# A change to a kernel

A Trainium2 kernel in raw Bass. Each change is traced through the code before it is run; then its result is given, and at the end why.

## The inputs

From the reference program:

~~~python
kernel_name = 'mk_gnn_ffn_d4_gnn_r16_bab3b4'
~~~

The reference program's inputs, by name, type and shape:

~~~text
x: float32 [625, 512]
src: int32 [20000]
dst: int32 [20000]
edge_attr_4: float32 [20000, 4]
edge_attr_8: float32 [20000, 8]
L0_gnn_W1: float32 [512, 512]
L0_gnn_b1: float32 [512]
L0_gnn_W2: float32 [512, 512]
L0_gnn_b2: float32 [512]
L0_ffn_Ws: float32 [512, 8]
L0_ffn_bs: float32 [8]
L0_ffn_W1: float32 [8, 512, 128]
L0_ffn_b1: float32 [8, 128]
L0_ffn_W2: float32 [8, 128, 512]
L0_ffn_b2: float32 [8, 512]
L1_gnn_W_up0: float32 [128, 128]
L1_gnn_W_up1: float32 [128, 128]
L1_gnn_W_mlp1: float32 [8, 64]
L1_gnn_W_mlp2: float32 [64, 64]
L1_gnn_W_mlp3: float32 [64, 64]
L1_gnn_W_mlp4: float32 [64, 512]
L1_gnn_W_out0: float32 [256, 128]
L1_gnn_W_out1: float32 [256, 128]
L1_ffn_W1: float32 [128, 512]
L1_ffn_b1: float32 [128]
L1_ffn_W2: float32 [128, 128]
L1_ffn_b2: float32 [128]
L1_ffn_W3: float32 [512, 128]
L1_ffn_b3: float32 [512]
L2_gnn_W: float32 [512, 1024]
L2_gnn_b: float32 [512]
L2_ffn_W_ih: float32 [4, 2048, 512]
L2_ffn_W_hh: float32 [4, 2048, 512]
L2_ffn_b_ih: float32 [4, 2048]
L2_ffn_b_hh: float32 [4, 2048]
L2_ffn_W_sel: float32 [4, 1536]
L2_ffn_b_sel: float32 [4]
L3_gnn_W_l: float32 [512, 512]
L3_gnn_b_l: float32 [512]
L3_gnn_W_r: float32 [512, 512]
L3_gnn_gamma: float32 [512]
L3_gnn_beta: float32 [512]
L3_ffn_w_q: float32 [512, 512]
L3_ffn_keys: float32 [8, 256, 2, 32]
L3_ffn_weight_down_embed: float32 [4096, 512]
L3_ffn_weight_up_embed: float32 [4096, 512]
~~~

## The kernel

This version passes the check below. Parts that the changes do not touch are left out, as marked.

~~~python
from contextlib import ExitStack
import numpy as np
import concourse.bass as bass
from concourse import mybir
F32 = mybir.dt.float32
F16 = mybir.dt.float16
BF16 = mybir.dt.bfloat16
I32 = mybir.dt.int32
U32 = mybir.dt.uint32
ALU = mybir.AluOpType
ACT = mybir.ActivationFunctionType
X_AXIS = mybir.AxisListType.X
ds = bass.ds
N = 625
D = 512
NT, TN = 5, 125
KC = D // 128
E = 20000
TE = 125
ET = E // TE
UNIT = 2 * TE
# ... lines 22 to 28 stand in the diff
HALVES = ((0, 313), (313, 312))
BANK = 512
EXPERTS, EXPERT_F = 8, 128
MUL, HIDDEN, RADIAL = 128, 64, 8
SILU_2MOM = 1.679177
CELLS, GATES = 4, 4 * D
CELL_COLS = 2 * KC * GATES
PAIRS = CELLS * CELLS
# ... lines 37 to 80 left out
def stage_graph(nc, src_in, dst_in, dst_rows_in, iota, ident, ones, src_i, dst_f, adj, count, dis, rcount, bounds, more):
    RING = UT
    SETS = 3
    with ExitStack() as ctx:
# ... lines 85 to 102 left out
        best = sb("vote_best", [2 * GROUPS, 1], F32)
# ... lines 104 to 119 left out
        with nc.psum_tensor("ps_adj", [128, 8 * BANK], F32) as ps:
            with nc.Block() as block:
# ... lines 122 to 134 left out
                def _(v):
# ... lines 136 to 142 left out
                    v.sem_inc(ready, 1)
# ... lines 144 to 157 left out
                    v.sem_inc(ready, 1)
                    v.wait_ge(zeroed, 1)
                    link(nc.vector.tensor_reduce(best[:], ps[0:2 * GROUPS, VOTES * BANK:VOTES * BANK + UNITS], X_AXIS, ALU.max))
                    v.sem_inc(ready, 1)
# ... lines 162 to 168 left out
                    v.sem_inc(ready, 1)
                    for j in range(NT):
                        first, units = bound(v, j, 0, UNITS - 1), bound(v, GROUPS + j, 1, UNITS)
                        with v.Fori(0, units) as i:
                            unit = nc.s_assert_within(first + i, 0, UNITS - 1, skip_runtime_bounds_check_because="first + count is at most the number of units")
                            for r in range(RING):
                                v.wait_ge(used[j], i * RING + (r + 1))
                                nc.vector.tensor_scalar(hot_s[r][:], iota_h[0:TE, :], src_f[:, ds(unit * RING + r, 1)], None, ALU.is_equal).then_inc(hots[j], 1)
                                nc.vector.tensor_scalar(hot_d[r][:], iota_h[0:TE, j * TN:(j + 1) * TN], dst_f[:, ds(unit * RING + r, 1)], None, ALU.is_equal).then_inc(hots[j], 1)
# ... lines 178 to 182 left out
                    v.sem_inc(ready, 1)
# ... lines 184 to 189 left out
                def _(a):
                    a.wait_ge(ready, 4)
                    for j in range(NT):
# ... lines 193 to 195 left out
                        nc.scalar.copy(adj[:, 0:4, j * TN:(j + 1) * TN], ps[0:TN, at:at + 4 * TN].rearrange("p (s n) -> p s n", s=4)).then_inc(moved, 1)
                        nc.scalar.copy(adj[:, 4, j * TN:(j + 1) * TN], ps[0:TN, at + BANK:at + BANK + TN]).then_inc(moved, 1)
# ... lines 198 to 200 left out
                def _(pe):
                    pe.wait_ge(ready, 2)
                    nc.tensor.transpose(ps[0:2 * GROUPS, VOTES * BANK:VOTES * BANK + UNITS], votes[:], ident[0:UNITS, 0:UNITS]).then_inc(zeroed, 1)
# ... lines 204 to 231 left out
def stage_layernorm(nc, tag, ident, x, xn, xt=None, chunk=None, tiles=NT):
    chunk = chunk or (lambda c: slice(c * 128, (c + 1) * 128))
    with ExitStack() as ctx:
# ... lines 235 to 240 left out
        ps = [ctx.enter_context(nc.psum_tensor(f"{tag}_ps{b}", [128, BANK], F32)) for b in range(2)]
# ... lines 242 to 281 left out
def stage_aggregate(nc, tag, src, adj, out_t):
    with ExitStack() as ctx:
        ps = [ctx.enter_context(nc.psum_tensor(f"{tag}_ps{b}", [128, BANK], F32)) for b in range(4)]
# ... lines 285 to 309 left out
def stage_gcn_project(nc, tag, z_t, w, bias, dis, out, x):
    with ExitStack() as ctx:
        tmp = [ctx.enter_context(nc.sbuf_tensor(f"{tag}_tmp{b}", [TN, D], F32)) for b in range(2)]
        ps = [ctx.enter_context(nc.psum_tensor(f"{tag}_ps{b}", [128, BANK], F32)) for b in range(2)]
# ... lines 314 to 361 left out
def layer_experts(nc, x, ident, ones, ws, bs, w1, b1, w2, b2):
    with ExitStack() as ctx:
        def sb(name, shape, dt=F32):
            return ctx.enter_context(nc.sbuf_tensor(name, shape, dt))
        xn, xt = sb("moe_xn", [TN, NT, D]), sb("moe_xt", [128, KC, N])
# ... lines 367 to 377 left out
        S = {k: new_semaphore(nc, "moe_" + k) for k in ("step", "no_made", "lg_ready", "neg_ready", "exp_ready", "h_raw", "h_ready", "y_ready", "y_used", "g_turned", "g_moved")}
# ... lines 379 to 456 left out
def stage_edge_mlp(nc, feats_in, w1_in, w2_in, w3_in, h3_dram):
    CH = 500
    ROUNDS = E // CH // 4
    with ExitStack() as ctx:
# ... lines 461 to 466 left out
        ps = [[ctx.enter_context(nc.psum_tensor(f"mlp_ps{b}{l}", [128, BANK], F32)) for l in range(3)] for b in range(2)]
# ... lines 468 to 522 left out
def stage_up(nc, xt, up, up0_in, up1_in, up_dram):
    with ExitStack() as ctx:
        w0 = ctx.enter_context(nc.sbuf_tensor("up_w0", [MUL, MUL], F32))
        w1 = ctx.enter_context(nc.sbuf_tensor("up_w1", [MUL, MUL], F32))
        ps = [ctx.enter_context(nc.psum_tensor(f"up_ps{b}", [128, BANK], F32)) for b in range(NT)]
# ... lines 528 to 546 left out
def stage_jobs(nc, iota, bounds, table, first_table, first_count):
    ROW0 = NT
    with ExitStack() as ctx:
# ... lines 550 to 555 left out
        with nc.Block() as block:
            @block.vector
            def _(v):
                link = linker(v, step)
                first = lambda j: b[:, j:j + 1]
# ... lines 561 to 632 left out
def add_messages(nc, v, S, msg, acc, i, offset):
    v.wait_ge(S["acc"], i + 1)
    for b in range(2):
        part = msg[:, ds(offset + b * BANK, BANK)]
        last = nc.vector.tensor_tensor(part, acc[b][0:TN, :], part, ALU.add)
# ... lines 638 to 647 left out
    S = {k: new_semaphore(nc, f"{tag}_{k}") for k in ("tpw", "hot", "dot", "ws0", "out", "vec", "acc", "added", "idx", "seen", "cleared", "h3_in", "ready", "summed")}
    return S, [new_semaphore(nc, f"{tag}_snd_in{a}") for a in range(UT)]
def stage_first_messages(nc, up_dram, h3_dram, B, first_table, first_count, msg):
    S, snd_in = message_semaphores(nc, "fm")
# ... lines 652 to 694 left out
def stage_message_out(nc, tag, msg, wo0_in, wo1_in, ident, x, out, tiles):
    with ExitStack() as ctx:
# ... lines 697 to 704 left out
        with nc.Block() as block:
# ... lines 706 to 723 left out
            def _(a):
                for i, t in enumerate(tiles):
                    if i >= 2:
                        a.wait_ge(ready, i - 1)
                    for b in range(2):
                        k = 2 * i + b
                        a.wait_ge(turned, k + 1)
                        nc.scalar.copy(mt[i % 2][:, 4 * b:4 * b + 4, :], ps_t[k % 4][:, 0:4 * TN].rearrange("p (c n) -> p c n", c=4)).then_inc(moved, 1)
# ... lines 732 to 738 left out
def layer_tensor_product(nc, x, x_first, ident, src_in, dst_in, bounds, whh, msg, attrs_in, feats_in, up0_in, up1_in, w1_in, w2_in, w3_in, w4_in,
                         wo0_in, wo1_in, up_dram, h3_dram):
    at = [0]
    def spare(parts, cols, dt=F32):
# ... lines 743 to 746 left out
    for k, cols, dt in (("idx", 1, I32), ("snd", D, F32), ("hot", TN, F32), ("ws0", MUL, F32), ("dot", MUL, F32), ("m", 1024, F32)):
# ... lines 748 to 750 left out
    with ExitStack() as ctx:
# ... lines 752 to 754 left out
        xt = spare(128, 4 * N).rearrange("p (c n) -> p c n", c=4)
# ... lines 756 to 781 left out
def layer_ode(nc, x, x_first, ident, ones, B, src_msg, w1t_in, b1_in, w2t_in, b2_in, b2_row_in, w3_in, w3t_in, b3_in, b3_row_in, whh_in, whh):
# ... lines 783 to 785 left out
    UN = 4
    CHUNK = GATES // 2
    with ExitStack() as ctx:
# ... lines 789 to 793 left out
        xn, xt = sb("ode_xn", [TN, 1, D]), spare(top, KC * TN).rearrange("p (c n) -> p c n", c=KC)
# ... lines 795 to 808 left out
        part, psum_b = sb("ode_part", [128, 1]), sb("ode_p", [128, 1])
# ... lines 810 to 815 left out
        BUSY, BUSY_A, BUSY_B = 2, 384, 320
# ... lines 817 to 822 left out
        S = {k: new_semaphore(nc, "ode_" + k) for k in ("step", "made", "b3_wide", "ps", "ps_z0", "setup", "a", "b", "wa", "wu", "wz", "zb", "p", "s", "out", "outused")}
# ... lines 824 to 875 left out
        def quarters(ps, w, col, start, stop):
            for j in range(4):
                m = nc.tensor.matmul(ps[32 * j:32 * j + 32, 0:1], w[:, 32 * j:32 * j + 32], col, start=start, stop=stop, skip_group_check=True)
            return m
        def busy(cols, rounds=BUSY):
            for _ in range(rounds):
                for j in range(4):
                    nc.tensor.matmul(ps_busy[32 * j:32 * j + 32, 0:cols], busy_w[:, 32 * j:32 * j + 32], busy_x[:, 0:cols], start=True, stop=True, skip_group_check=True)
# ... lines 884 to 886 left out
        def sum_piece(a, b, third):
            lo_col, hi_col = THIRDS[third]
            for lo, hi in NODE_QUARTERS:
                m = nc.tensor.matmul(acc[b][lo:hi, lo_col:hi_col], B["hot"][a][:, lo:hi], B["m"][a][:, b * BANK + lo_col:b * BANK + hi_col],
                                     start=(a == 0 and third == 0), stop=(a == UT - 1), skip_group_check=True)
            if (b, third) == (1, 2):
                m.then_inc(M["acc" if a else "summed"], 1)
        def weight_piece(a, third):
            lo_col, hi_col = THIRDS[third]
            for lo, hi in EDGE_QUARTERS:
                m = nc.tensor.matmul(ps_w[a][lo:hi, lo_col:hi_col], B["h3"][:, a * TE + lo:a * TE + hi], B["w4"][:, lo_col:hi_col],
                                     start=True, stop=True, skip_group_check=True)
# ... lines 899 to 908 stand in the diff
                weight_piece(0, n - 18)
            else:
                busy(cols + MORE)
        def job_gap(pe, i, r, s):
            if (r, s) == (0, 1):
                pe.wait_ge(M["vec"], i * UT + 2)
                pe.sem_inc(M["ready"], 1)
                busy(EVENT_GAP, 1)
            elif (r, s) == (2, 1):
                pe.wait_ge(M["vec"], i * UT + (UT + 1))
                pe.sem_inc(M["ready"], 1)
                busy(EVENT_GAP, 1)
            elif (r, s) == (2, 2):
                pe.wait_ge(M["h3_in"], i * 16 + 32)
                pe.sem_inc(M["ready"], 1)
                busy(EVENT_GAP, 1)
            elif (r, s) == (3, 2):
                pe.wait_ge(M["added"], i + 2)
                pe.sem_inc(M["ready"], 1)
                busy(EVENT_GAP, 1)
            else:
                busy(BANK, 1)
        def steps_tensor(pe, i, fill, gap):
            for r in range(UN):
                k = i * (4 * UN) + 4 * r
                b = b_col[r]
                for s in range(4):
                    fill(6 * r + (0, 2, 3, 4)[s], BUSY_A)
                    pe.wait_ge(S["a"], k + (s + 1))
                    quarters(ps_a, w2t, a_col[:], False, True).then_inc(S["wa"], 1)
                    if s == 0:
                        pe.wait_ge(S["zb"], i * (2 * UN) + (2 * r + 1))
                        quarters(ps_u, ident, zh[:], True, False)
                        fill(6 * r + 1, BUSY_B)
                    elif s == 1:
                        quarters(ps_u, ident, zh[:], True, False)
                        pe.wait_ge(S["zb"], i * (2 * UN) + (2 * r + 2))
                        quarters(ps_z, m0_parts, ones16[:], False, False)
                        quarters(ps_z, mt_sixth, b[:, 0:1], False, False)
                        gap(r, s)
                    elif s == 2:
                        quarters(ps_u, ident, zf[:], True, False)
                        quarters(ps_z, mt_third, b[:, 1:2], False, False)
                        gap(r, s)
                    else:
                        quarters(ps_z, mt_third, b[:, 2:3], False, False)
                        fill(6 * r + 5, BUSY_B)
                    pe.wait_ge(S["b"], k + (s + 1))
                    if s < 3:
                        quarters(ps_u, mt_full if s == 2 else mt_half, b[:, s:s + 1], False, True).then_inc(S["wu"], 1)
                    else:
                        quarters(ps_z, mt_sixth, b[:, 3:4], False, True).then_inc(S["wz"], 1)
                    quarters(ps_a, b2_parts, ones16[:], True, False)
# ... lines 962 to 976 left out
        def step_sum(v, i, r):
            b = b_col[r]
            v.wait_ge(S["b"], i * (4 * UN) + (4 * r + 4))
            nc.vector.scalar_tensor_tensor(part[:], b[:, 1:2], 2.0, b[:, 0:1], ALU.mult, ALU.add).then_inc(S["s"], 1)
            v.wait_ge(S["s"], i * UN + (r + 1))
            nc.vector.scalar_tensor_tensor(psum_b[:], b[:, 2:3], 2.0, part[:], ALU.mult, ALU.add).then_inc(S["p"], 1)
            v.wait_ge(S["p"], i * UN + (r + 1))
            nc.vector.tensor_tensor(sums[:, ds(i * UN + (r + 1), 1)], psum_b[:], b[:, 3:4], ALU.add).then_inc(S["out"], 1)
        with nc.Block() as block:
            @block.sync
            def _(sp):
                with sp.Fori(0, SHADOW + 1) as i:
                    tile = table_load(sp, table, 0, i, ET - UT)
                    sp.wait_ge(M["tpw"], i * UT + UT)
                    sp.dma_start(B["h3"][0:HIDDEN, :], h3_dram[:, ds(tile * TE, UNIT)]).then_inc(M["h3_in"], 16)
# ... lines 992 to 996 left out
            def _(pe):
                for _ in range(8):
                    busy(BANK)
                pe.sem_inc(M["tpw"], UT)
# ... lines 1001 to 1010 left out
            def _(a):
                nc.scalar.activation(warm[:], b2[:], ACT.Tanh)
                with a.Fori(0, SHADOW) as i:
                    steps_scalar(a, i)
            @block.vector
            def _(v):
# ... lines 1017 to 1020 left out
                v.sem_inc(M["vec"], UT)
                v.sem_inc(M["added"], 1)
                v.sem_inc(S["out"], UN)
                with v.Fori(0, SHADOW) as i:
# ... lines 1025 to 1030 left out
                    step_sum(v, i, 2)
                    add_messages(nc, v, M, msg, acc, i, offset)
                    edge_products(nc, v, M, snd_in, B, ps_w, i, 1, tile, column)
                    step_sum(v, i, 3)
        with nc.Block() as block:
# ... lines 1036 to 1042 stand in the diff
                    steps_scalar(a, i)
            @block.vector
            def _(v):
                with v.Fori(SHADOW, STEPS // UN) as i:
                    for r in range(UN):
                        step_sum(v, i, r)
            split_weights(nc, block, ctx, whh_in, whh)
        with nc.Block() as block:
            @block.vector
            def _(v):
# ... lines 1053 to 1058 left out
                assert a_buf is sums
                link(nc.vector.tensor_scalar(sums[:], sums[:], DT / 6, None, ALU.mult))
                v.sem_inc(S["setup"], 1)
# ... lines 1062 to 1074 left out
def split_weights(nc, block, ctx, whh_in, whh):
    PIECE = 512
# ... lines 1077 to 1085 left out
    def _(sp):
        sp.sem_inc(scaled, 2)
        with sp.Fori(0, CELLS) as s:
            for m in range(PIECES):
                sp.wait_ge(scaled, s * PIECES + (m + 1))
                c, part = m // (GATES // PIECE), m % (GATES // PIECE)
                sp.dma_start(raw[m % 2][:], whh_in[:, ds((s * KC + c) * GATES + part * PIECE, PIECE)]).then_inc(piece_in[m % 2], 16)
    @block.gpsimd
    def _(g):
        with g.Fori(0, CELLS) as s:
            for m in range(PIECES):
# ... lines 1097 to 1100 left out
                g.sem_inc(seen, 1)
                nc.gpsimd.tensor_scalar(big[:], raw[m % 2][:], 64.0, None, ALU.mult).then_inc(scaled, 1)
                g.wait_ge(scaled, s * PIECES + (m + 3))
                g.sem_inc(seen, 1)
                nc.gpsimd.tensor_copy(hi, big[:]).then_inc(step, 1)
                g.wait_ge(step, k + 1)
                g.sem_inc(seen, 1)
                nc.gpsimd.tensor_tensor(rest[:], big[:], hi, ALU.subtract).then_inc(step, 1)
                g.wait_ge(step, k + 2)
                g.sem_inc(seen, 1)
                nc.gpsimd.tensor_scalar(rest[:], rest[:], 2048.0, None, ALU.mult).then_inc(step, 1)
                g.wait_ge(step, k + 3)
                g.sem_inc(seen, 1)
                nc.gpsimd.tensor_copy(lo, rest[:]).then_inc(step, 1)
def stage_mean_project(nc, tag, xt, z_t, w_self, w_mean, bias, rcount, h):
    with ExitStack() as ctx:
        tmp = [ctx.enter_context(nc.sbuf_tensor(f"{tag}_tmp{b}", [TN, D], F32)) for b in range(2)]
        ps = [ctx.enter_context(nc.psum_tensor(f"{tag}_ps{b}", [128, BANK], F32)) for b in range(4)]
# ... lines 1119 to 1139 left out
def stage_add(nc, tag, x, parts):
    step = new_semaphore(nc, tag + "_added")
    with nc.Block() as block:
        @block.vector
        def _(v):
            link = linker(v, step)
            for part in parts:
                for i in range(NT):
                    last = nc.vector.tensor_tensor(x[:, i, :], x[:, i, :], part[:, i, :], ALU.add)
                link(last)
def layer_mean(nc, x, ident, adj, rcount, w_in, b_in):
    with ExitStack() as ctx:
# ... lines 1152 to 1154 left out
        xn, xt, z_t = sb("sage_xn", [TN, NT, D]), sb("sage_xt", [128, KC, N]), sb("sage_zt", [128, KC, N])
# ... lines 1156 to 1161 left out
QUADS = CELLS * 16
BLOCKS, BLOCK = 3, 156
EARLY = N - BLOCKS * BLOCK
def stage_input_gates(nc, xt, wih_in, bias_a_in, bias_b_in, bias, scale, xg):
    STORE = 2 * KC
    with ExitStack() as ctx:
# ... lines 1168 to 1172 left out
        ps = [ctx.enter_context(nc.psum_tensor(f"ig_ps{b}", [128, BANK], F32)) for b in range(4)]
        S = {k: new_semaphore(nc, "ig_" + k) for k in ("ready", "moved", "bias", "bias_in")}
# ... lines 1175 to 1177 left out
        with nc.Block() as block:
# ... lines 1179 to 1187 left out
            def _(a):
                for l in range(groups):
                    a.wait_ge(S["moved"], STORE * (l + 1))
                    a.dma_start(xg[l // 2, l % 2, :, 0:EARLY, :], out[l % 2][:]).then_inc(stored[l % 2], 16)
# ... lines 1192 to 1205 left out
            def _(v):
                nc.vector.memset(scale[:], 0.5).then_inc(S["bias"], 1)
                v.wait_ge(S["bias"], 1)
                nc.vector.memset(scale[:].rearrange("p (s q) -> p s q", s=CELLS)[:, :, 2 * KC:3 * KC], 1.0).then_inc(S["bias"], 1)
# ... lines 1210 to 1212 left out
                for k in range(QUADS):
# ... lines 1214 to 1217 left out
                    nc.vector.tensor_scalar(out[l % 2][:, :, u], ps[k % 4][:, 0:EARLY], bias[:, k:k + 1], scale[:, k:k + 1], ALU.add, ALU.mult).then_inc(S["moved"], 1)
def stage_input_logits(nc, xt, wselx, bsel, xsel):
    with ExitStack() as ctx:
        ps = [ctx.enter_context(nc.psum_tensor(f"il_ps{b}", [128, BANK], F32)) for b in range(2)]
        ready, step = (new_semaphore(nc, "il_" + k) for k in ("ready", "step"))
        with nc.Block() as block:
            @block.tensor
            def _(pe):
                for b, (at, n) in enumerate(HALVES):
                    for c in range(KC):
                        m = nc.tensor.matmul(ps[b][0:CELLS, 0:n], wselx[:, c, :], xt[:, c, at:at + n], start=(c == 0), stop=(c == KC - 1))
                m.then_inc(ready, 1)
            @block.vector
            def _(v):
                link = linker(v, step)
                link(nc.vector.memset(xsel[:], 0.0))
                link(nc.vector.memset(xsel[0:CELLS + 1, :], 1.0))
                v.wait_ge(ready, 1)
                for b, (at, n) in enumerate(HALVES):
                    last = nc.vector.tensor_scalar(xsel[0:CELLS, at:at + n], ps[b][0:CELLS, 0:n], bsel[:], None, ALU.add)
                link(last)
# ... lines 1239 to 1246 stand in the diff
    with ExitStack() as ctx:
        def sb(name, shape, dt=F32):
            return ctx.enter_context(nc.sbuf_tensor(name, shape, dt))
        xgb = sb("xg_buf", [128, UN, CELLS * 16])
        xg0 = sb("xg_first", [128, 16])
# ... lines 1252 to 1254 left out
        ccur = act[:, IFG:IFG + KC]
        out_tanh = sb("out_gate_tanh", [128, KC])
        parts = sb("input_and_forget_part", [128, 2 * KC])
        gsb = sb("gate_rows", [128, D])
        ok, tc = sb("out_gate", [128, KC]), sb("tanh_c", [128, KC])
        wgated = sb("wsel_out_gate", [128, KC, PAIRS])
        xcol = sb("xsel_now", [128, UN])
        late_w, late_out = sb("late_w", [128, KC * 128]), sb("late_out", [128, BLOCK, GROUP])
# ... lines 1263 to 1276 stand in the diff
            def _(sp):
                sp.dma_start(xg0[:].rearrange("p (h e) -> p h e", h=2), xg[0, :, :, 0, :].rearrange("h p e -> p h e")).then_inc(S["xg0_in"], 16)
                def load_gates(g, token):
                    for h in range(2):
                        sp.dma_start(xgb[:, g, :].rearrange("p (s h e) -> p s h e", s=CELLS, h=2)[:, :, h, :], xg[:, h, :, ds(token, 1), :].rearrange("s p t e -> p s (t e)")).then_inc(xg_in[g], 16)
                def load_late(g, quad):
                    cols = slice(g * PER * 128, (g + 1) * PER * 128)
                    sp.dma_start(late_w[:, cols], wih_in[ds(quad, 1), :, cols].rearrange("j k m -> k (j m)")).then_inc(late_in[g], 16)
                def gates_of_next_turn(i, g):
                    sp.wait_ge(S["xg_used"], i * UN + (g + 1))
# ... lines 1287 to 1289 left out
                    load_late(g, 0)
                sp.sem_inc(S["late_stored"], 16)
                with sp.Fori(0, BLOCKS) as o:
                    with sp.Fori(0, QUADS // GROUP) as group:
                        with sp.Fori(0, GROUP) as u:
# ... lines 1295 to 1301 stand in the diff
                    with sp.Fori(QUADS, TURNS - 1) as r:
                        for g in range(UN):
                            gates_of_next_turn(o * TURNS + r, g)
                    sp.wait_ge(S["late_stored"], o * (2 * QUADS) + (2 * QUADS + 16))
                    for g in range(UN):
                        gates_of_next_turn(o * TURNS + (TURNS - 1), g)
                with sp.Fori(BLOCKS * TURNS, LOOPS - 1) as i:
                    for g in range(UN):
                        gates_of_next_turn(i, g)
                for g in range(UN):
                    sp.wait_ge(late_in[g], 16 * (BLOCKS * QUADS + 1))
# ... lines 1313 to 1321 stand in the diff
                def cell(k):
                    v.wait_ge(S["acted"], k + 1)
                    nc.vector.scalar_tensor_tensor(parts[:], act[:, 0:2 * KC], 1.0, act[:, 2 * KC:4 * KC], ALU.add, ALU.mult).then_inc(S["fi"], 1)
                    v.wait_ge(S["fi"], k + 1)
                    nc.vector.scalar_tensor_tensor(ccur, parts[:, KC:2 * KC], 0.5, parts[:, 0:KC], ALU.mult, ALU.add).then_inc(S["c_ready"], 1)
                    v.wait_ge(S["out_acted"], k + 1)
                    nc.vector.tensor_scalar(ok[:], out_tanh[:], 1.0, 1024.0, ALU.add, ALU.mult).then_inc(S["o"], 1)
                    nc.vector.scalar_tensor_tensor(wgated[:], out_tanh[:].unsqueeze(2).broadcast_to([128, KC, PAIRS]), 1.0, wsel[:, 0:KC, :], ALU.add, ALU.mult).then_inc(S["w_ready"], 1)
                    v.wait_ge(S["o"], k + 1)
                    v.sem_inc(S["seen_v"], 1)
                    v.wait_ge(S["tanh_c"], k + 1)
                    nc.vector.tensor_tensor(hcur[:], ok[:], tc[:], ALU.mult).then_inc(S["h_made"], 1)
                    nc.vector.tensor_tensor(hpair[:, :, 2], ok[:], tc[:], ALU.mult).then_inc(S["h_made"], 1)
                    v.wait_ge(S["h_made"], k * 2 + 2)
                    nc.vector.tensor_tensor(hpair[:, :, 3], hcur[:], hpair[:, :, 2], ALU.subtract).then_inc(S["hp_ready"], 1)
                def choose(k):
                    v.wait_ge(S["logits"], k)
                    nc.vector.tensor_reduce(hits[:], psl[0:1, 0:PAIRS].rearrange("p (e o) -> p e o", e=CELLS), X_AXIS, ALU.min).then_inc(S["best"], 1)
# ... lines 1340 to 1349 stand in the diff
                def turn(i):
                    for q in range(UN):
                        step(i * UN + (q + 1))
                        choose(i * UN + (q + 2))
                with v.Fori(0, BLOCKS) as o:
                    with v.Fori(0, QUADS // GROUP) as group:
                        with v.Fori(0, GROUP) as u:
                            quad = v.snap(group * GROUP + u)
# ... lines 1358 to 1364 stand in the diff
                with v.Fori(BLOCKS * TURNS, LOOPS - 1) as i:
                    turn(i)
                last = (LOOPS - 1) * UN
                for q in range(UN):
                    step(last + q + 1)
# ... lines 1370 to 1372 left out
            def _(a):
                def cell(k):
                    a.wait_ge(S["gates"], k + 1)
                    nc.scalar.activation(act[:, 0:IFG], psc[:, 0:IFG], ACT.Tanh).then_inc(S["acted"], 1)
                    a.wait_ge(S["out_gate"], k + 1)
                    nc.scalar.activation(out_tanh[:], psq[:, 0:KC], ACT.Tanh).then_inc(S["out_acted"], 1)
                    a.wait_ge(S["c_ready"], k + 1)
                    nc.scalar.activation(tc[:], ccur, ACT.Tanh, scale=0.5).then_inc(S["tanh_c"], 1)
                cell(0)
                with a.Fori(0, LOOPS) as i:
                    for q in range(UN):
                        k = i * UN + (q + 1)
                        a.wait_ge(S["best"], k)
                        a.sem_inc(S["seen_a"], 1)
# ... lines 1387 to 1393 stand in the diff
                            with a.Else():
                                move(2)
                        with a.Else():
                            with a.If(s < 1 << 24):
                                move(1)
# ... lines 1399 to 1401 left out
            @block.gpsimd
            def _(g):
                nc.gpsimd.tensor_copy(xcol[:], xsel[:, 1:1 + UN]).then_inc(S["kept"], 1)
                g.wait_ge(S["h_made"], 1)
                nc.gpsimd.tensor_copy(hist[:, 0:1, :], hcur[:]).then_inc(S["kept"], 1)
# ... lines 1407 to 1429 stand in the diff
            @block.tensor
            def _(pe):
                pe.wait_ge(S["init"], 6)
                pe.wait_ge(S["xg0_in"], 16)
                for q in range(UN):
                    pe.wait_ge(xg_in[q], 32)
                    pe.wait_ge(late_in[q], 16)
# ... lines 1437 to 1443 stand in the diff
                        pe.wait_ge(S["c_ready"], k)
                        for c in range(KC):
                            nc.tensor.matmul(psl[0:1, 0:PAIRS], ccur[:, c:c + 1], wsel[:, KC + c, :], start=False, stop=False, skip_group_check=True)
                        pe.wait_ge(S["w_ready"], k)
                        pe.sem_inc(S["seen_pe"], 1)
                        pe.wait_ge(S["tanh_c"], k)
                        for c in range(KC):
                            m = nc.tensor.matmul(psl[0:1, 0:PAIRS], tc[:, c:c + 1], wgated[:, c, :], start=False, stop=(c == KC - 1), skip_group_check=True)
                        m.then_inc(S["logits"], 1)
                        def products(e, part, c, out, lo, hi, start):
                            for j in range(4):
                                at = e * CELL_COLS + (part * KC + c) * GATES + j * D
                                m = nc.tensor.matmul(out[32 * j:32 * j + 4, :], hpair[:, c, 2 - 2 * part:6 - 2 * part], whh[:, at + lo:at + hi],
# ... lines 1457 to 1489 stand in the diff
                            with pe.Else():
                                recurrent(2)
                        with pe.Else():
                            with pe.If(s < 1 << 24):
                                recurrent(1)
                            with pe.Else():
                                recurrent(0)
                        def turn(out, block_no, last):
                            for j in range(4):
                                m = nc.tensor.matmul(out[32 * j:32 * j + 32, :], gsb[:, block_no * 128 + 32 * j:block_no * 128 + 32 * j + 32], gsel[:, int(block_no == 1), :],
# ... lines 1500 to 1526 stand in the diff
        turned, used = new_semaphore(nc, "ho_turned"), new_semaphore(nc, "ho_used")
        with nc.Block() as block:
            @block.tensor
            def _(pe):
# ... lines 1531 to 1541 left out
def layer_lstm(nc, x, ident, whh, wih_in, bih_in, bhh_in, wsel_h_in, wsel_x_in, bsel_in, pairs_in, gsel_in, xg):
    with ExitStack() as ctx:
        def sb(name, shape):
            return ctx.enter_context(nc.sbuf_tensor(name, shape, F32))
        wcell, bsel, gsel = sb("l_wcell", [128, 2 * KC, CELLS]), sb("l_bsel", [CELLS, 1]), sb("l_gsel", [128, 2, KC])
        wsel, pairs = sb("l_wsel", [128, 2 * KC, PAIRS]), sb("l_pairs", [128, PAIRS])
        xt = sb("l_xt", [128, KC, N])
        bias, scale = sb("l_bias", [128, QUADS]), sb("l_scale", [128, QUADS])
        with nc.sbuf_tensor("l_xn", [TN, NT, D], F32) as xn:
            stage_layernorm(nc, "l_ln", ident, x, xn, xt)
        stage_input_gates(nc, xt, wih_in, bih_in, bhh_in, bias, scale, xg)
# ... lines 1553 to 1558 left out
        with nc.Block() as block:
            @block.vector
            def _(v):
                link = linker(v, step)
                for c in range(2 * KC):
                    last = nc.vector.tensor_tensor(wsel[:, c, :].rearrange("p (e o) -> p e o", e=CELLS), wcell[:, c, :].unsqueeze(2).broadcast_to([128, CELLS, CELLS]),
# ... lines 1565 to 1569 left out
def layer_batchnorm(nc, x, ident, adj, rcount, wl_in, bl_in, wr_in, gamma_in, beta_in):
    with ExitStack() as ctx:
# ... lines 1572 to 1575 left out
        xn, xt, z_t, h = sb("bn_xn", [TN, NT, D]), sb("bn_xt", [128, KC, N]), sb("bn_zt", [128, KC, N]), sb("bn_h", [TN, NT, D])
# ... lines 1577 to 1584 left out
        ps = [ctx.enter_context(nc.psum_tensor(f"bn_ps{b}", [128, BANK], F32)) for b in range(2)]
        made, ready, step, squared, summed, rooted = (new_semaphore(nc, "bn_" + k) for k in ("made", "ready", "step", "squared", "summed", "rooted"))
        with nc.Block() as block:
# ... lines 1588 to 1608 left out
            def _(v):
# ... lines 1610 to 1620 left out
                for i in range(NT):
                    last = nc.vector.tensor_tensor(sq[:, i, :], h[:, i, :], r[:], ALU.mult)
                link(last)
                for i in range(NT):
                    last = nc.vector.tensor_tensor(h[:, i, :], sq[:, i, :], beta[:], ALU.add)
                link(last)
                for i in range(NT):
                    last = nc.vector.scalar_tensor_tensor(sq[:, i, :], h[:, i, :], 0.0, xn[:, i, :], ALU.max, ALU.add)
                link(last)
        stage_add(nc, "bn", x, [sq])
def layer_peer(nc, x, ident, wq_in, keys_in, wd_in, wu_in):
    with ExitStack() as ctx:
# ... lines 1633 to 1636 left out
        xn, xt, qt = sb("pe_xn", [TN, NT, D]), sb("pe_xt", [128, KC, N]), sb("pe_qt", [128, KC, N])
# ... lines 1638 to 1667 left out
        S = {k: new_semaphore(nc, "pe_" + k) for k in ("sims", "neg", "exp", "heads", "joined", "gated", "down", "gelu", "turned", "wt", "out", "added", "seen", "cleared")}
# ... lines 1669 to 1769 left out
def build(nc, a, out, stages=STAGES):
# ... lines 1771 to 1774 left out
    with ExitStack() as ctx:
# ... lines 1776 to 1778 left out
        ident, ones = sb("ident", [128, 128]), sb("ones", [128, 1])
# ... lines 1780 to 1810 left out
        msg, x_first = messages.enter_context(nc.sbuf_tensor("messages", [TN, GROUPS * 1024], F32)), messages.enter_context(nc.sbuf_tensor("x_first", [TN, 1, D], F32))
# ... lines 1812 to 1892 left out
~~~

## The check

Each version is built for the chip and then run in the instruction-level simulator with its race detector on. The run must end, and the outputs must be finite and agree with the reference within bounds. A version can fail by a data race, a semaphore race, a deadlock, NaN or inf, wrong values, a read of memory that it has not written, or a refusal by the build. The simulator fills memory that was never written with NaN and refuses most reads of bytes that still belong to an earlier tile.

## Change 1, to the kernel above

~~~diff
--- before.py
+++ after.py
@@ -22,7 +22,7 @@
 UNITS = E // UNIT
 UT = UNIT // TE
 GROUPS = NT + 1
-SHADOW = 100
+SHADOW = UNITS + NT
 JOBS = NT * UNITS
 FIRST_JOBS = UNITS + JOBS - (SHADOW - 1)
 LN_EPS = 1e-5
@@ -899,10 +899,12 @@
             if third == 2:
                 m.then_inc(M["tpw"], 1)
         def job_slot(n, cols):
-            if n < 6:
-                sum_piece(0, n // 3, n % 3)
-            elif n < 9:
-                weight_piece(1, n - 6)
+            if n == 0:
+                return
+            elif n < 7:
+                sum_piece(0, (n - 1) // 3, (n - 1) % 3)
+            elif n < 10:
+                weight_piece(1, n - 7)
             elif 12 <= n < 18:
                 sum_piece(1, (n - 12) // 3, n % 3)
             elif 18 <= n < 21:
@@ -1036,7 +1038,7 @@
             @block.tensor
             def _(pe):
                 with pe.Fori(SHADOW, STEPS // UN) as i:
-                    steps_tensor(pe, i, lambda n, cols: busy(cols), lambda r, s: None)
+                    steps_tensor(pe, i, lambda n, cols: busy(cols) if n else None, lambda r, s: None)
             @block.scalar
             def _(a):
                 with a.Fori(SHADOW, STEPS // UN) as i:
@@ -1239,8 +1241,7 @@
 def stage_lstm(nc, whh, xt, wih_in, bias, scale, xg, xsel, pairs, wsel, ident, gsel, hist):
     UN = 2
     LOOPS = (N - 1) // UN
-    AHEAD = 2
-    FIRST = 2 * 128
+    FIRST = 3 * 128
     IFG = 3 * KC
     assert 1 + LOOPS * UN == N
     TURNS, PER, GROUP = BLOCK // UN, KC // UN, 2 * KC
@@ -1263,14 +1264,14 @@
         xg_groups = xg.rearrange("s h p t e -> (s h) p t e")
         hits = sb("best_hits", [1, CELLS], mybir.dt.uint8)
         code = hits[:].bitcast(I32)
-        psg = ctx.enter_context(nc.psum_tensor("ps_rows", [128, CELLS * FIRST], F32))
-        psf, pso = (ctx.enter_context(nc.psum_tensor(n, [128, BANK], F32)) for n in ("ps_rows_forget", "ps_rows_out"))
+        psg = ctx.enter_context(nc.psum_tensor("ps_rows", [128, CELLS - 1, BANK], F32))
+        pso = ctx.enter_context(nc.psum_tensor("ps_rows_out", [128, BANK], F32))
         psc, psq, psl = (ctx.enter_context(nc.psum_tensor(n, [128, BANK], F32)) for n in ("ps_gates", "ps_out_gate", "ps_logits"))
         ps_late = ctx.enter_context(nc.psum_tensor("ps_late", [128, BANK], F32))
         xg_in = [new_semaphore(nc, f"xg_in{g}") for g in range(UN)]
         late_in = [new_semaphore(nc, f"late_in{g}") for g in range(UN)]
         S = {k: new_semaphore(nc, "lstm_" + k) for k in (
-            "xg0_in", "init", "c_ready", "o", "w_ready", "h_made", "hp_ready", "logits", "best", "rows_first", "rows_forget", "rows_out", "evac_a", "evac_f", "evac_o",
+            "xg0_in", "init", "c_ready", "o", "w_ready", "h_made", "hp_ready", "logits", "best", "rows_first", "rows_out", "evac_a", "evac_o",
             "gates", "out_gate", "acted", "out_acted", "fi", "tanh_c", "kept", "seen_v", "seen_a", "seen_g", "seen_pe", "xg_used", "late_used", "late_moved", "late_stored")}
         with nc.Block() as block:
             @block.sync
@@ -1295,7 +1296,7 @@
                             quad = sp.snap(group * GROUP + u)
                             for g in range(UN):
                                 gates_of_next_turn(o * TURNS + quad, g)
-                                sp.wait_ge(S["late_used"], o * (UN * QUADS) + quad * UN + (g + 1))
+                                sp.wait_ge(S["late_used"], o * (UN * TURNS) + quad * UN + (g + 1))
                                 load_late(g, quad + 1)
                         sp.wait_ge(S["late_moved"], o * QUADS + group * GROUP + GROUP)
                         sp.dma_start(xg_groups[ds(group, 1), :, ds(o * BLOCK + EARLY, BLOCK), :].rearrange("q p t e -> p (q t) e"), late_out[:]).then_inc(S["late_stored"], 16)
@@ -1313,9 +1314,8 @@
             @block.vector
             def _(v):
                 nc.vector.memset(hpair[:], 0.0).then_inc(S["init"], 1)
-                for b in range(2):
-                    nc.vector.memset(psg[:, b * BANK:(b + 1) * BANK], 0.0).then_inc(S["init"], 1)
-                nc.vector.memset(psf[:], 0.0).then_inc(S["init"], 1)
+                for b in range(CELLS - 1):
+                    nc.vector.memset(psg[:, b, :], 0.0).then_inc(S["init"], 1)
                 nc.vector.memset(pso[:], 0.0).then_inc(S["init"], 1)
                 nc.vector.memset(ccur, 0.0).then_inc(S["init"], 1)
                 v.wait_ge(S["init"], 6)
@@ -1340,10 +1340,8 @@
                 def step(k):
                     v.wait_ge(S["kept"], k * 2)
                     v.sem_inc(S["seen_v"], 1)
-                    v.wait_ge(S["rows_forget"], k)
-                    nc.vector.tensor_copy(gsb[:, 256:384], psf[:, 0:128]).then_inc(S["evac_f"], 1)
                     v.wait_ge(S["rows_out"], k)
-                    nc.vector.tensor_copy(gsb[:, 384:512], pso[:, 0:128]).then_inc(S["evac_o"], 1)
+                    nc.vector.tensor_copy(gsb[:, FIRST:D], pso[:, 0:128]).then_inc(S["evac_o"], 1)
                     cell(k)
                 cell(0)
                 choose(1)
@@ -1358,7 +1356,7 @@
                             turn(v.snap(o * TURNS + quad))
                             v.wait_ge(S["late_stored"], o * (2 * QUADS) + group * 16 + 16)
                             v.sem_inc(S["seen_v"], 1)
-                            v.wait_ge(S["late_used"], o * (UN * QUADS) + quad * UN + UN)
+                            v.wait_ge(S["late_used"], o * (UN * TURNS) + quad * UN + UN)
                             nc.vector.tensor_scalar(late_out[:, :, ds(u, 1)].rearrange("p t e -> p (t e)"), ps_late[:, 0:BLOCK], bias[:, ds(quad, 1)], scale[:, ds(quad, 1)], ALU.add, ALU.mult).then_inc(S["late_moved"], 1)
                     with v.Fori(QUADS, TURNS) as r:
                         turn(v.snap(o * TURNS + r))
@@ -1387,7 +1385,10 @@
                         s = a.value_load(code[0:1, 0:1])
                         def move(e):
                             a.wait_ge(S["rows_first"], k)
-                            nc.scalar.copy(gsb[:, 0:FIRST], psg[:, e * FIRST:(e + 1) * FIRST]).then_inc(S["evac_a"], 1)
+                            if e < CELLS - 1:
+                                nc.scalar.copy(gsb[:, 0:FIRST], psg[:, e, 0:FIRST]).then_inc(S["evac_a"], 1)
+                            else:
+                                nc.scalar.copy(gsb[:, 0:FIRST].rearrange("p (b m) -> p b m", m=128), psg[:, :, FIRST:BANK]).then_inc(S["evac_a"], 1)
                         with a.If(s < 1 << 16):
                             with a.If(s < 1 << 8):
                                 move(3)
@@ -1407,23 +1408,22 @@
                 def keep(k):
                     g.wait_ge(S["h_made"], k * 2 + 1)
                     nc.gpsimd.tensor_copy(hist[:, ds(k, 1), :], hcur[:]).then_inc(S["kept"], 1)
-                def turn(i, job):
+                def turn(i, job, ahead):
                     for q in range(UN):
                         k = i * UN + (q + 1)
                         keep(k)
                         g.wait_ge(xg_in[q], i * 32 + 64)
                         g.sem_inc(S["seen_g"], 1)
-                        if job is not None:
-                            g.wait_ge(late_in[1 - q], job * 16 + (16 + 16 * q))
-                            g.sem_inc(S["seen_g"], 1)
+                        g.wait_ge(late_in[1 - q], job * 16 + (16 + 16 * q * ahead))
+                        g.sem_inc(S["seen_g"], 1)
                         nc.gpsimd.tensor_copy(xcol[:, q:q + 1], xsel[:, ds(k + UN, 1)]).then_inc(S["kept"], 1)
                 with g.Fori(0, BLOCKS) as o:
                     with g.Fori(0, QUADS) as quad:
-                        turn(g.snap(o * TURNS + quad), g.snap(o * QUADS + quad))
+                        turn(g.snap(o * TURNS + quad), g.snap(o * QUADS + quad), 1)
                     with g.Fori(QUADS, TURNS) as r:
-                        turn(g.snap(o * TURNS + r), None)
+                        turn(g.snap(o * TURNS + r), g.snap(o * QUADS + QUADS), 0)
                 with g.Fori(BLOCKS * TURNS, LOOPS - 1) as i:
-                    turn(i, None)
+                    turn(i, BLOCKS * QUADS, 0)
                 for q in range(UN):
                     keep((LOOPS - 1) * UN + q + 1)
                     g.sem_inc(S["kept"], 1)
@@ -1437,7 +1437,7 @@
                 pe.wait_ge(S["kept"], 1)
                 nc.tensor.matmul(psc[:, 0:IFG], ident[:], xg0[:, 0:IFG], start=True, stop=True).then_inc(S["gates"], 1)
                 nc.tensor.matmul(psq[:, 0:KC], ident[:], xg0[:, IFG:16], start=True, stop=True).then_inc(S["out_gate"], 1)
-                def turn_of_two(i, block):
+                def turn_of_two(i, token):
                     for q in range(UN):
                         k = i * UN + (q + 1)
                         nc.tensor.matmul(psl[0:1, 0:PAIRS], xcol[:, q:q + 1], pairs[:], start=True, stop=False, skip_group_check=True)
@@ -1457,33 +1457,31 @@
                                                      start=start, stop=(part == 1 and c == KC - 1), skip_group_check=True)
                             return m
                         def first(e, part, c):
-                            return products(e, part, c, psg[:, e * FIRST:(e + 1) * FIRST], 0, FIRST, part == 0 and c == 0 and e % 2 == 0)
+                            if e < CELLS - 1:
+                                return products(e, part, c, psg[:, e, 0:FIRST], 0, FIRST, (part, c) == (0, 0))
+                            for b in range(CELLS - 1):
+                                m = products(e, part, c, psg[:, b, FIRST:BANK], b * 128, (b + 1) * 128, False)
+                            return m
+                        def out_gate(e, part, c):
+                            return products(e, part, c, pso[:, 0:128], FIRST, D, (part, c) == (0, 0))
                         pe.wait_ge(S["hp_ready"], k)
-                        for c in range(AHEAD):
-                            for e in range(CELLS):
-                                first(e, 0, c)
+                        for e in range(CELLS):
+                            first(e, 0, 0)
                         pe.wait_ge(S["best"], k)
                         pe.sem_inc(S["seen_pe"], 1)
                         s = pe.value_load(code[0:1, 0:1])
                         def recurrent(e):
                             for part in range(2):
                                 for c in range(KC):
-                                    if (part, c) >= (0, AHEAD):
+                                    if (part, c) > (0, 0):
                                         m = first(e, part, c)
                             m.then_inc(S["rows_first"], 1)
                             for part in range(2):
                                 for c in range(KC):
-                                    m = products(e, part, c, psf[:, 0:128], 256, 384, (part, c) == (0, 0))
-                            m.then_inc(S["rows_forget"], 1)
-                            for part in range(2):
-                                for c in range(KC):
-                                    m = products(e, part, c, pso[:, 0:128], 384, 512, (part, c) == (0, 0))
+                                    m = out_gate(e, part, c)
                             m.then_inc(S["rows_out"], 1)
-                            for j in range(4):
-                                nc.tensor.matmul(psc[32 * j:32 * j + 32, 0:IFG], ident[:, 32 * j:32 * j + 32], xgb[:, q, e * 16:e * 16 + IFG], start=True, stop=False, skip_group_check=True)
-                            for j in range(4):
-                                m = nc.tensor.matmul(psq[32 * j:32 * j + 32, 0:KC], ident[:, 32 * j:32 * j + 32], xgb[:, q, e * 16 + IFG:(e + 1) * 16], start=True, stop=False, skip_group_check=True)
-                            m.then_inc(S["xg_used"], 1)
+                            nc.tensor.matmul(psc[:, 0:IFG], ident[:], xgb[:, q, e * 16:e * 16 + IFG], start=True, stop=False, skip_group_check=True)
+                            nc.tensor.matmul(psq[:, 0:KC], ident[:], xgb[:, q, e * 16 + IFG:(e + 1) * 16], start=True, stop=False, skip_group_check=True).then_inc(S["xg_used"], 1)
                         with pe.If(s < 1 << 16):
                             with pe.If(s < 1 << 8):
                                 recurrent(3)
@@ -1500,27 +1498,23 @@
                                                      start=False, stop=last, skip_group_check=True)
                             return m
                         def late(n):
-                            if block is not None:
-                                c = q * PER + n
-                                m = nc.tensor.matmul(ps_late[:, 0:BLOCK], late_w[:, c * 128:(c + 1) * 128], xt[:, c, ds(block * BLOCK + EARLY, BLOCK)], start=(c == 0), stop=(c == KC - 1))
-                                if n == PER - 1:
-                                    m.then_inc(S["late_used"], 1)
+                            c = q * PER + n
+                            m = nc.tensor.matmul(ps_late[:, 0:BLOCK], late_w[:, c * 128:(c + 1) * 128], xt[:, c, ds(token, BLOCK)], start=(c == 0), stop=(c == KC - 1))
+                            if n == PER - 1:
+                                m.then_inc(S["late_used"], 1)
                         pe.wait_ge(S["evac_a"], k)
                         turn(psc[:, 0:KC], 0, False)
                         turn(psc[:, 2 * KC:3 * KC], 1, False)
-                        pe.wait_ge(S["evac_f"], k)
                         turn(psc[:, KC:2 * KC], 2, True).then_inc(S["gates"], 1)
-                        late(0)
                         pe.wait_ge(S["evac_o"], k)
                         turn(psq[:, 0:KC], 3, True).then_inc(S["out_gate"], 1)
+                        late(0)
                         late(1)
-                with pe.Fori(0, BLOCKS) as o:
-                    with pe.Fori(0, QUADS) as quad:
-                        turn_of_two(pe.snap(o * TURNS + quad), o)
-                    with pe.Fori(QUADS, TURNS) as r:
-                        turn_of_two(pe.snap(o * TURNS + r), None)
-                with pe.Fori(BLOCKS * TURNS, LOOPS) as i:
-                    turn_of_two(i, None)
+                assert LOOPS == (BLOCKS + 1) * TURNS
+                with pe.Fori(0, BLOCKS + 1) as o:
+                    token = pe.snap((o + 1) % (BLOCKS + 1) * BLOCK + (EARLY - BLOCK))
+                    with pe.Fori(0, TURNS) as r:
+                        turn_of_two(pe.snap(o * TURNS + r), token)
 def stage_hist_out(nc, hist, ident, x):
     with ExitStack() as ctx:
         ps = [ctx.enter_context(nc.psum_tensor(f"ho_ps{b}", [128, BANK], F32)) for b in range(2)]
~~~

### Trace

1. Hunks in order.
   - `SHADOW` goes from 100 to `UNITS + NT`.
   - `job_slot`: slot 0 becomes empty, and the `sum_piece(0)` and `weight_piece(1)` slots move one later.
   - The second ODE loop drops `busy` at n = 0.
   - LSTM: `AHEAD` goes and `FIRST` becomes 384. `psg` is `[128, 3, 512]`, and `psf`, `rows_forget` and `evac_f` go.
   - SP and Vector scale their `late_used` waits by `UN * TURNS`.
   - The memsets cover three `psg` banks, and `step` has one evacuation.
   - Scalar `move` gets a strided form for e = 3.
   - GpSimd waits on `late_in` in every turn.
   - PE: new `first` and `out_gate`, whole-width `ident` matmuls, `late` in every turn after `evac_o`, and one nested loop with a modulo `token`.

2. `SHADOW`: UNITS = 20000/250 = 80, so SHADOW = 85. FIRST_JOBS = 80 + 400 - 84 = 396, where it was 381. The shadow loop covers 84 jobs and the first stage covers the rest, so the two still sum to 480. The two ODE loops meet at SHADOW. The table code is left out. The printed formulas carry the constant through.

3. Slots: `fill` is called with 0, 1, 2, 3, 4, 5 per r, so n runs 0..23 in order.
   - n = 1..6 gives `sum_piece(0, 0..1, 0..2)`, and third 0 (`start`) comes first in each bank.
   - n = 7..9 gives `weight_piece(1, 0..2)`.
   - n = 10, 11 are busy, and 12..20 are unchanged.

   Does the shift cross a gap? Gap (0,1) follows n = 2 and waits `vec >= i*UT + 2`, so `ps_w[1]` is free before n = 7. The `acc` banks are freed by `added >= i+1` at gap (3,2) of the trip before. The next h3 load waits `tpw`, met at n = 9, and its own use is behind gap (2,2), after n = 15. Order holds.

4. Could the later `summed` (n = 6, in r = 1) deadlock? PE reaches it after the four `b` waits of r = 0. Vector's `step_sum(v, i, 0)` waits for those same values. The Vector lines 1025-1030 and the Scalar waits are left out. The preset `S["out"]` by UN shows a one-trip slack on the result columns, so no cycle appears in print. Dropping `busy` at n = 0 removes only filler matmuls and no wait.

5. PSUM space: `psg` 3, `pso` 1, `psc`/`psq`/`psl` 3, `ps_late` 1, which is 8 banks, the full budget and no more. `init` counts hpair 1 + 3 + pso 1 + ccur 1 = 6, matching both waits for 6.

6. Bits in `psg`: at each k the order is e = 0, 1, 2, 3 for (0,0). The first three have `start=True`, each clearing its whole bank in quadrant j. Expert 3 then writes columns 384:512 of each bank with `start=False`. Does it add to old data? The Trainium skill's PSUM page says a matmul without the flag overwrites where the bit is clear, and all three clears came first. So expert 3 overwrites, and later pieces in `recurrent` accumulate. No later `start` touches these banks in that step, as `recurrent` takes only (part, c) > (0,0). Rows 4..31 of each quadrant keep the memset zeros.

7. Expert 3 columns: b = 0, 1, 2 take whh columns 0:128, 128:256, 256:384. `move(3)` copies `psg[:, :, 384:512]` as [3,128] into `gsb[:, 0:384]` viewed as [3,128], so gate order is right. The read steps within a partition across banks, and Scalar may read PSUM. `rows_first` is on the last b = 2 matmul, and matmuls complete in program order.

8. Bank conflicts: while Scalar reads the `psg` banks, PE writes `pso`, `psc` and `psq`, then waits `evac_a >= k`. The next step's early `first` comes after that. Vector reads `pso` after `rows_out`, and PE waits `evac_o >= k` before moving on. `psc` is rewritten after `c_ready >= k`, which follows `acted`. `psq` is rewritten after `w_ready >= k`, which follows `out_acted`. All are separated.

9. The removed `evac_f` wait: what did it carry? It ordered gsb 256:384, now written by Scalar before `evac_a`, and Vector's `kept` wait. `xcol[:, q]` for step k is written at k-2, at kept = 2k-2. Vector's `step(k-1)` waits that value before its `evac_o`, and PE waits `evac_o >= k-1` in the previous step. The chain survives. Rewriting gsb at k+1 waits `rows_first` or `rows_out`, issued behind the `turn` matmuls of k.

10. Whole `ident` matmuls: output [128, 12] and [128, 4], `start=True` clearing all four quadrants, same values as four quarters. `xg_used` is on the second, behind the first in order.

11. `late_used`: PE now increments at every k, so after turn i, step q it is 2i + q + 1. TURNS = 78. SP waits 156*o + 2*quad + g + 1, exactly that. For o = 1, quad 0, g 0 it is 157, the first `late` of turn 78. Vector waits 156*o + 2*quad + 2, also exact.

12. Is `late_w` ordered? After quad 63 the halves stand at 16*(64(o+1)+1).
    - Step k with q = 1 at quad 63 waits `late_in[0] >= 16*(o*64+65)`, and PE reads half 0 at k+1.
    - Turn 64, q = 0 waits `late_in[1]` at the same value, before half 1 is read.
    - GpSimd's `kept` of step k gates Vector's `step(k+1)`, its `evac_o(k+1)`, then PE's `late`, which now sits behind that wait.
    - The last loop waits 16*193 = 3088, the final count.

    SP next overwrites half g only after `late_used` in the new block. No wait exceeds what is supplied.

13. `ps_late` write after read: Vector's read of quad comes before its next `step`'s `evac_o` in a strict FIFO queue, and PE's `late` follows that `evac_o`. Tail turns write `ps_late` with nobody reading. Quad 0 of the next block starts anew with `start=(c == 0)`.

14. `token`: o = 0, 1, 2 gives 157, 313, 469, and 469 + 156 = 625 = N. o = 3 gives 1..156, harmless and in range. LOOPS = 312 = 4*78, so the assertion holds. Whether the builder lowers `%` and bounds it to 0..3 is unprinted. The divisor is a constant 4. Nothing printed refuses it.

15. Weighing: no fault was found. The riskiest new access is PE reading `late_w` in the tail turns, closed by `g.wait_ge(late_in[1 - q], job * 16 + (16 + 16 * q * ahead))` through `kept` and `evac_o`. Residual doubt lies with the modulo expression and the unseen ODE and table lines. The forecast is a pass.

Verdict before the run: it passes the check (chance of passing: 82 in 100).

### Result

The version passed the check. It also gave the right result on a Trainium2 chip.

## Why change 1 passed

A near version failed with a data race:

~~~text
RaceCondition: Single-core race (core 0)
READ(xsel_now) without proper synchronization with prior op WRITE(xsel_now) which is Pool instruction #737, but this READ is only synchronized with Pool instructions through #735.
Prior Instruction I-7733 :  PL TensorCopy out=[dt.float32@xsel_now_set:[[2, 128], [1, 1]]] in=[dt.float32@l_xsel_set:R[Pool_tmp_7738][[625, 128], [1, 1]]]  update:S[lstm_kept]++1
Current Instruction I-7936 :  PE Matmult out=[dt.float32@ps_logits_set:[[512, 1], [1, 16]]] in=[dt.float32@l_pairs_set:[[16, 128], [1, 16]], dt.float32@xsel_now_set:[[2, 128], [1, 1]]] start_tensor_calc=True stop_tensor_calc=False tile_size=(128, 32) tile_position=(0, 0) 
~~~

From that version to this one (the hunks that bear on the fault; 3 others are left out):

~~~diff
--- before.py
+++ after.py
@@ -1341,4 +1341,6 @@
                     v.wait_ge(S["kept"], k * 2)
                     v.sem_inc(S["seen_v"], 1)
+                    v.wait_ge(S["rows_out"], k)
+                    nc.vector.tensor_copy(gsb[:, FIRST:D], pso[:, 0:128]).then_inc(S["evac_o"], 1)
                     cell(k)
                 cell(0)
@@ -1388,6 +1390,4 @@
                             else:
                                 nc.scalar.copy(gsb[:, 0:FIRST].rearrange("p (b m) -> p b m", m=128), psg[:, :, FIRST:BANK]).then_inc(S["evac_a"], 1)
-                            a.wait_ge(S["rows_out"], k)
-                            nc.scalar.copy(gsb[:, FIRST:D], pso[:, e, :]).then_inc(S["evac_o"], 1)
                         with a.If(s < 1 << 16):
                             with a.If(s < 1 << 8):
~~~

The easiest place to break was PE's read of `xcol` at the top of a step. Inside the turns PE never waits on `kept` for it; its only printed wait on `kept`, for 1 before the first turn, covers the initial copy. Pool writes the column for step k+1 during step k-1, which brings `kept` to 2k. In `step(k)`, Vector runs `v.wait_ge(S["kept"], k * 2)`, then `nc.vector.tensor_copy(gsb[:, FIRST:D], pso[:, 0:128]).then_inc(S["evac_o"], 1)`. PE runs `pe.wait_ge(S["evac_o"], k)` before step k+1, so that semaphore carries Pool's write to PE.

The near version gave this copy to Scalar, inside `move`, which has no `kept` wait. The latest Vector work PE had waited on in step k was then `hp_ready`, `w_ready` and `best` at k, all made after Vector's wait for 2k-2 but before its wait for 2k. The message matches: PE's Matmult I-7936 reads `xsel_now`, written by Pool instruction #737 (I-7733), yet is synchronized only through #735.

The deciding rule comes from the message and the code: an order must reach the reader through waits. The removed `evac_f` had carried the same chain, and `evac_o`, which Vector signalled before the change too, still carries it. PE's tail reads of `late_w` rest on this path too, through Pool's `late_in` wait. The run and the chip result both came out right.

The trace in hindsight. The forecast was right. Step 9 decided it: the write for step k lands at kept = 2k-2, Vector's `step(k-1)` waits that value, and PE waits `evac_o >= k-1`. The near version's message shows this link is needed. Step 12 applies the same chain to `late_w`, and its 3088 recounts. Step 4 rested on left-out Vector and Scalar lines, and step 3's claim that `tpw` is met at n = 9 needs an increment from unprinted lines. Step 2's job split follows the printed formula only. The result settles these doubts for this program, and the build's acceptance of the `%` in step 14.

To carry over. When an evacuation copy moves to another engine or a semaphore is removed, list which other engines' writes its increment carried to the waiter, and recount the waits that precede it on the engine that now signals.
